# Reworked matmul tiling and issue order in the attention chunk loop: score products, carried-state numerators and value products

A Trainium2 kernel in raw Bass, reviewed for correctness before it was run.

## The reference

~~~python
import numpy as np
import jax
import jax.numpy as jnp
def _softmax(x, axis=-1):
    return jax.nn.softmax(x, axis=axis)
def _gelu(x):
    return jax.nn.gelu(x, approximate=True)
def _silu(x):
    return jax.nn.silu(x)
def _sigmoid(x):
    return jax.nn.sigmoid(x)
def _layernorm(x, axis=-1, eps=1e-05):
    m = jnp.mean(x, axis=axis, keepdims=True)
    v = jnp.var(x, axis=axis, keepdims=True)
    return (x - m) / jnp.sqrt(v + eps)
def _scatter_add(tgt, idx, src, axis=0):
    return tgt.at[idx].add(src)
def _segment_sum(src, seg, n):
    return jax.ops.segment_sum(src, seg, n)
kernel_name = 'mk_macaron_d1_jaxref_r4_82e7c3'
def setup_inputs(seed: int=0):
    np.random.seed(seed)
    _w = jnp.asarray
    def _L0_attn_setup():
        import jax, jax.numpy as jnp
        import numpy as np
        B, L, E, H = (1, 1024, 256, 16)
        D = E // H
        EPS = 1e-06
        key = jax.random.key(seed)
        k1, k2, k3 = jax.random.split(key, 3)
        x = jax.random.normal(k1, (B, L, E), dtype=jnp.float32)
        qkv_w = jax.random.normal(k2, (E, 3 * E), dtype=jnp.float32) / np.sqrt(E)
        qkv_b = jnp.zeros((3 * E,), dtype=jnp.float32)
        out_w = jax.random.normal(k3, (E, E), dtype=jnp.float32) / np.sqrt(E)
        out_b = jnp.zeros((E,), dtype=jnp.float32)
        return {'x': x, 'qkv_w': qkv_w, 'qkv_b': qkv_b, 'out_w': out_w, 'out_b': out_b}
    _L0_attn_in = _L0_attn_setup()
    def _L0_ffn_setup():
        import jax, jax.numpy as jnp
        import numpy as np
        DIM = 256
        HIDDEN = 768
        SCALE = 1.0 / 127.0
        def _dequant(w_int, dtype):
            return w_int.astype(dtype) * jnp.asarray(SCALE, dtype)
        key = jax.random.key(seed)
        k_x, k_g, k_u, k_d = jax.random.split(key, 4)
        x = jax.random.normal(k_x, (4, 512, DIM), dtype=jnp.float32)
        w_gate = jax.random.randint(k_g, (HIDDEN, DIM), -127, 128, dtype=jnp.int32)
        w_up = jax.random.randint(k_u, (HIDDEN, DIM), -127, 128, dtype=jnp.int32)
        w_down = jax.random.randint(k_d, (DIM, HIDDEN), -127, 128, dtype=jnp.int32)
        return {'x': x, 'w_gate': w_gate, 'w_up': w_up, 'w_down': w_down}
    _L0_ffn_in = _L0_ffn_setup()
    _d = {'L0_attn_x': _L0_attn_in['x'], 'L0_attn_qkv_w': _L0_attn_in['qkv_w'], 'L0_attn_qkv_b': _L0_attn_in['qkv_b'], 'L0_attn_out_w': _L0_attn_in['out_w'], 'L0_attn_out_b': _L0_attn_in['out_b'], 'L0_ffn_w_gate': _L0_ffn_in['w_gate'], 'L0_ffn_w_up': _L0_ffn_in['w_up'], 'L0_ffn_w_down': _L0_ffn_in['w_down']}
    _x0 = _d['L0_attn_x']
    _d['L0_attn_x'] = jax.random.normal(jax.random.fold_in(jax.random.key(seed), 1), (8, 1024, 256), dtype=_x0.dtype)
    del _x0
    return _d
def reference(L0_attn_x, L0_attn_qkv_w, L0_attn_qkv_b, L0_attn_out_w, L0_attn_out_b, L0_ffn_w_gate, L0_ffn_w_up, L0_ffn_w_down):
    def _L0_attn_ref(x, qkv_w, qkv_b, out_w, out_b):
        import jax, jax.numpy as jnp
        import numpy as np
        B, L, E, H = (1, 1024, 256, 16)
        D = E // H
        EPS = 1e-06
        b, l, e = x.shape
        qkv = x @ qkv_w + qkv_b
        q, k, v = jnp.split(qkv, 3, axis=-1)
        q = q.reshape(b, l, H, D).transpose(0, 2, 1, 3)
        k = k.reshape(b, l, H, D).transpose(0, 2, 1, 3)
        v = v.reshape(b, l, H, D).transpose(0, 2, 1, 3)
        q_prime = jax.nn.elu(q) + 1.0
        k_prime = jax.nn.elu(k) + 1.0
        kv_prod = jnp.einsum('bhld,bhle->bhlde', k_prime, v)
        kv_cumsum = jnp.cumsum(kv_prod, axis=2)
        context = jnp.einsum('bhld,bhlde->bhle', q_prime, kv_cumsum)
        k_cumsum = jnp.cumsum(k_prime, axis=2)
        norm = jnp.einsum('bhld,bhld->bhl', q_prime, k_cumsum)
        output = context / (norm[..., None] + EPS)
        output = output.transpose(0, 2, 1, 3).reshape(b, l, e)
        return output @ out_w + out_b
    def _L0_ffn_ref(x, w_gate, w_up, w_down):
        import jax, jax.numpy as jnp
        import numpy as np
        DIM = 256
        HIDDEN = 768
        SCALE = 1.0 / 127.0
        def _dequant(w_int, dtype):
            return w_int.astype(dtype) * jnp.asarray(SCALE, dtype)
        wg = _dequant(w_gate, x.dtype)
        wu = _dequant(w_up, x.dtype)
        wd = _dequant(w_down, x.dtype)
        gate = jnp.einsum('bsd,hd->bsh', x, wg)
        up = jnp.einsum('bsd,hd->bsh', x, wu)
        h = jax.nn.silu(gate) * up
        return jnp.einsum('bsh,dh->bsd', h, wd)
    x = L0_attn_x
    x = x + 0.5 * _L0_ffn_ref(_layernorm(x, axis=-1), L0_ffn_w_gate, L0_ffn_w_up, L0_ffn_w_down)
    x = x + _L0_attn_ref(_layernorm(x, axis=-1), L0_attn_qkv_w, L0_attn_qkv_b, L0_attn_out_w, L0_attn_out_b)
    x = x + 0.5 * _L0_ffn_ref(_layernorm(x, axis=-1), L0_ffn_w_gate, L0_ffn_w_up, L0_ffn_w_down)
    return x
_drawn_inputs = setup_inputs
def setup_inputs(seed=0):
    import zlib
    import numpy as np
    out = dict(_drawn_inputs(seed))
    spreads = {'L0_attn_qkv_b': (0.0, 2.0), 'L0_attn_out_b': (0.0, 2.0)}
    factors = {'L0_attn_qkv_w': 24.792, 'L0_attn_out_w': 8.0}
    for name, (base, spread) in spreads.items():
        noise = np.random.default_rng([zlib.crc32(name.encode()), seed]).standard_normal(out[name].shape)
        drawn = base * np.exp(spread * noise) if base else spread * noise
        out[name] = jnp.asarray(drawn.astype(out[name].dtype))
    for name, factor in factors.items():
        out[name] = (out[name] * factor).astype(out[name].dtype)
    return out
~~~

## The kernel before

This version passed the check below.

Parts that the change does not touch are left out, as marked.

~~~python
from contextlib import ExitStack
import concourse.bass as bass
from concourse import mybir
FP32 = mybir.dt.float32
FP16 = mybir.dt.float16
I32 = mybir.dt.int32
ALU = mybir.AluOpType
ACT = mybir.ActivationFunctionType
AX = mybir.AxisListType
P = 128
B, L, E, H = 8, 1024, 256, 16
D = E // H
F = 768
HALF = L // 2
T = HALF // P
KE = E // P
KF = F // P
ROWS = 2 * D
LN_EPS = 1e-5
DEN_EPS = 1e-6
W_SCALE = 1.0 / 127.0
XN_UP = 1024.0
H_UP = 0.5
W_UP = 1024.0
O_UP = 4.0
LIMITS = ((128.0, 0.0), (128.0, 0.0), (128.0, 0.0), (16.0, 2.0 ** -6), (16.0, 2.0 ** -6), (4096.0, 0.0))
NL = len(LIMITS)
BIG = 0
TR = 4
DOWN = 6
NUM = 6
STATE = 7
LAG = 2
NS = 2 * KF
N_LN = 6
N_GU = 4 * KF
N_DN = 8
N_CH = 2 * T
N_PROJ = 8
N_VP = 4
def build(nc, x, w_gate, w_up, w_down, w_qkv, b_cols, b_v, w_out, b_out, out):
    x_t = x.rearrange("b (h t p) e -> b h p t e", h=2, p=P)
    out_t = out.rearrange("b (h t p) e -> b h p t e", h=2, p=P)
    with ExitStack() as ctx:
        def sb(name, shape, dt=FP32):
            return ctx.enter_context(nc.sbuf_tensor(name, shape, dt))
        def sem(name):
            return ctx.enter_context(nc.semaphore(name))
        ps = ctx.enter_context(nc.psum_tensor("ps", [P, 8, 512], FP32))
        wg = sb("wg", [P, KE, F])
        wu = sb("wu", [P, KE, F])
        wd = sb("wd", [P, KF, E])
        wqkv = sb("wqkv", [P, KE, 3 * E])
        wo = sb("wo", [P, KE, E])
        bqk = sb("bqk", [P, 4])
        minus_bqk = sb("minus_bqk", [P, 4])
        bqk_up = sb("bqk_up", [P, 4])
        bv_row = sb("bv_row", [1, E])
        bo_row = sb("bo_row", [1, E])
        bv = sb("bv", [P, E])
        bo = sb("bo", [P, E])
        ident = sb("ident", [P, P])
        ident16 = sb("ident16", [P, P], FP16)
        causal = sb("causal", [P, P])
        same_head = sb("same_head", [P, P])
        parity = sb("parity", [P, 2])
        ones = sb("ones", [P, HALF])
        minus_half = sb("minus_half", [P, T])
        den_eps = sb("den_eps", [P, 1])
        wg16 = sb("wg16", [P, KE, F], FP16)
        wu16 = sb("wu16", [P, KE, F], FP16)
        wd16 = sb("wd16", [P, KF, E], FP16)
        wqkv16 = sb("wqkv16", [P, KE, 2, 3 * E], FP16)
        wo16 = sb("wo16", [P, KE, 2, E], FP16)
        absmax = sb("absmax", [P, NL])
        absmax_all = sb("absmax_all", [P, NL])
        upper = sb("upper", [1, NL])
        lower = sb("lower", [1, NL])
        below = sb("below", [1, NL])
        above = sb("above", [1, NL])
        within = sb("within", [1, NL])
        spare_exp = sb("spare_exp", [P, 1])
        spare = sb("spare", [P, 10])
        all_within = sb("all_within", [1, 1])
        use_split = sb("use_split", [1, 1], I32)
        xin = sb("xin", [P, 2, T, E])
        xr = sb("xr", [P, 2, T, E])
        xb = sb("xb", [P, 2, T, E])
        xn = sb("xn", [P, T, E])
        xn16 = sb("xn16", [P, T, 2, E], FP16)
        xT = sb("xT", [P, 2, KE, HALF])
        stats = sb("stats", [P, T, 6])
        mean2 = sb("mean2", [P, T])
        gap = sb("gap", [P, T])
        gap2 = sb("gap2", [P, T])
        dev = sb("dev", [P, T])
        mean = sb("mean", [P, T])
        var_eps = sb("var_eps", [P, T])
        rstd = sb("rstd", [P, T])
        silu = sb("silu", [P, 2, HALF])
        hT = sb("hT", [P, 2, KF, HALF])
        h32 = sb("h32", [P, 2, HALF])
        elu_m = sb("elu_m", [P, 2, HALF])
        elu_e = sb("elu_e", [P, 2, HALF])
        elu_r = sb("elu_r", [P, 2, HALF])
        kT = sb("kT", [P, KE, HALF])
        qT = sb("qT", [P, KE, HALF])
        qz = sb("qz", [P, KE, 2, HALF])
        kcum = sb("kcum", [P, 2, KE, HALF])
        z = sb("z", [P, KE, HALF])
        k_tok = sb("k_tok", [P, T, E])
        v_tok = sb("v_tok", [P, T, H, 2 * D])
        scores = sb("scores", [P, 4, KE, 2, P])
        state = sb("state", [P, KE, P])
        den = sb("den", [P, KE, HALF])
        rden = sb("rden", [P, KE, HALF])
        oT = sb("oT", [P, KE, HALF])
        o32 = sb("o32", [P, KE, HALF])
        xT16 = xT[:, :, :, :].bitcast(FP16).rearrange("p h k (s n) -> p h k s n", s=2)
        hT16 = hT[:, :, :, :].bitcast(FP16).rearrange("p h k (s n) -> p h k s n", s=2)
        oT16 = oT[:, :, :].bitcast(FP16).rearrange("p k (s n) -> p k s n", s=2)
        tr16 = ps[:, TR:TR + 2, :].bitcast(FP16).rearrange("p s (f n) -> p s f n", f=KE)
        ffn_w_loaded = [sem("w_gate_loaded"), sem("w_up_loaded"), sem("w_down_loaded")]
        att_w_loaded = [sem("w_qkv_loaded"), sem("w_out_loaded")]
        biases_loaded = sem("biases_loaded")
        ffn_w_ready = sem("ffn_w_ready")
        consts_ready = sem("consts_ready")
        setup_steps = sem("setup_steps")
# ... lines 129 to 159 left out
        dn_done = sem("dn_done")
        res_done = sem("res_done")
        xb_done = sem("xb_done")
        vp_done = sem("vp_done")
# ... lines 164 to 179 left out
        ku_done = sem("ku_done")
        state_done = sem("state_done")
        pv_done = sem("pv_done")
        o_done = sem("o_done")
        op_done = sem("op_done")
        res2_done = sem("res2_done")
        block = ctx.enter_context(nc.Block())
        def either(eng, program):
            eng.wait_ge(branch_ready, 1)
            split = eng.value_load(use_split[0:1, 0:1], min_val=0, max_val=1)
            with eng.If(split == 0):
                program(False)
            with eng.Else():
                program(True)
        def v_heads(t, f):
            return v_tok[:, t, f * 8:f * 8 + 8, 0:D]
# ... lines 196 to 200 left out
        def _(sp):
# ... lines 202 to 214 left out
            with sp.Fori(1, B) as b:
                for h in range(2):
                    sp.wait_ge(res_done, b * N_DN + (2 * h + 2 + 2 - N_DN))
                    sp.dma_start(xin[:, h], x_t[b, h]).then_inc(x_loaded[h], 16)
                for h in range(2):
                    sp.wait_ge(res_done, b * N_DN + (4 + 2 * h + 2 + 2 - N_DN))
                    sp.dma_start(out_t[b - 1, h], xr[:, h]).then_inc(x_stored[h], 16)
            sp.wait_ge(res_done, (B - 1) * N_DN + 2 + 2)
            sp.dma_start(xin[:, 0], x_t[B - 1, 0]).then_inc(x_loaded[0], 16)
            for h in range(2):
                sp.wait_ge(res_done, (B - 1) * N_DN + 4 + 2 * h + 2 + 2)
                sp.dma_start(out_t[B - 1, h], xr[:, h]).then_inc(x_stored[h], 16)
            for h in range(2):
                sp.wait_ge(x_stored[h], 16 * (B + 1))
        @block.gpsimd
        def _(pool):
# ... lines 231 to 249 left out
            def add_b_out(b, h):
                pool.wait_ge(res_done, b * N_DN + (2 * h + 2 + 2))
                nc.gpsimd.tensor_tensor(xb[:, h], xr[:, h], bo[:, :].unsqueeze(1).broadcast_to([P, T, E]),
                                        ALU.add).then_inc(xb_done, 1)
            def attention_in(b, h):
                for f in range(KE):
                    pool.wait_ge(kq_done, b * N_PROJ + (4 * h + f + 1 + 2))
                    for v in range(2):
                        last = nc.gpsimd.tensor_tensor(qz[:, f, v, :], qT[:, f, :],
                                                       parity[:, v:v + 1].broadcast_to([P, HALF]), ALU.mult)
                    last.then_inc(qz_done, 1)
                for f in range(KE):
                    pool.wait_ge(kcum_done, b * 4 + (2 * h + f + 1))
                    nc.gpsimd.tensor_tensor(z[:, f, :], qT[:, f, :], kcum[:, h, f, :], ALU.mult).then_inc(z_done, 1)
            def lo_of_h(split, b, ffn, tiles):
                if split:
# ... lines 266 to 269 left out
            def lo_of_o(split, b, h, chunks):
                if split:
                    for c in chunks:
                        tok = slice(c * P, c * P + P)
                        pool.wait_ge(o_hi_done, b * N_CH + (T * h + c + 1))
                        nc.gpsimd.tensor_tensor(oT16[:, :, 1, tok], o32[:, :, tok], oT16[:, :, 0, tok],
                                                ALU.subtract).then_inc(o_lo_done, 1)
            def program(split):
# ... lines 278 to 307 left out
        def _(act):
            def copy_xt(split, h, at):
                act.wait_ge(xt_done, at)
                if split:
                    nc.scalar.activation(xT16[:, h, :, 0, :], tr16[:, 0], ACT.Copy).then_inc(xt_copied, 1)
                else:
                    nc.scalar.activation(xT[:, h], ps[:, TR:TR + KE, :], ACT.Copy).then_inc(xt_copied, 1)
            def hi_of_xn(split, at):
# ... lines 316 to 323 left out
            def gate(split, b, ffn, tiles, xn_at=None, copy=None):
                c_gate = W_SCALE / XN_UP
                for s in tiles:
                    n = NS * ffn + s
                    act.wait_ge(gu_done, b * N_GU + (n + 1))
                    act.wait_ge(h_done, b * N_GU + (n - 1 + 2))
                    nc.scalar.activation(silu[:, s % 2, :], ps[:, BIG + 2 * (s % 2), :], ACT.Silu,
                                         scale=c_gate).then_inc(silu_done, 1)
                    if s == tiles[-1] and xn_at is not None:
# ... lines 333 to 336 left out
            def attention(split, b, h, next_h, next_ln):
                c_att = 1.0 / (XN_UP * (W_UP if split else 1.0))
                for j in range(4):
                    bias = bqk[:, j:j + 1]
# ... lines 341 to 343 left out
                    if j % 2 == 0:
                        nc.scalar.activation(elu_m[:, 0, :], ps[:, BIG + j, :], ACT.Relu, bias=minus_bias,
                                             scale=-c_att).then_inc(relu_done, 1)
                    else:
                        act.wait_ge(min_done, b * 4 + (2 * h + j // 2 + 1))
                    nc.scalar.activation(elu_r[:, j % 2, :], ps[:, BIG + j, :], ACT.Relu, bias=bias, scale=c_att)
                    if j % 2 == 0:
                        act.wait_ge(relu_done, b * 4 + (2 * h + j // 2 + 1))
                    nc.scalar.activation(elu_e[:, j % 2, :], elu_m[:, j % 2, :], ACT.Exp,
                                         scale=c_att if j % 2 else -1.0).then_inc(elu_done, 1)
                for i in range(2):
                    act.wait_ge(kt_done, b * N_VP + (2 * h + i + 1))
# ... lines 356 to 362 left out
                for c in range(T):
                    if c == 2:
                        copy_xt(split, next_h, next_ln)
                    if split:
                        tok = slice(c * P, c * P + P)
                        act.wait_ge(o_done, b * N_CH + (T * h + c + 1))
                        nc.scalar.activation(oT16[:, :, 0, tok], o32[:, :, tok], ACT.Copy).then_inc(o_hi_done, 1)
            def program(split):
                copy_xt(split, 0, 1)
# ... lines 372 to 393 left out
            float32_of(1, wu)
            hi_of_xn(True, 1)
            float32_of(2, wd)
            either(act, program)
        @block.vector
        def _(dve):
# ... lines 400 to 442 left out
            def gate_times_up(split, b, ffn, tiles):
                c_up = W_SCALE * (H_UP if split else 1.0) / XN_UP
                for s in tiles:
                    n = NS * ffn + s
                    dve.wait_ge(silu_done, b * N_GU + (n + 1))
                    if split:
                        dve.wait_ge(h_lo_done, b * N_GU + (n - 1 + 2))
                    nc.vector.scalar_tensor_tensor(out=h32[:, s % 2, :] if split else hT[:, s // KF, s % KF, :],
                                                   in0=ps[:, BIG + 2 * (s % 2) + 1, :],
                                                   scalar=c_up, in1=silu[:, s % 2, :],
                                                   op0=ALU.mult, op1=ALU.mult).then_inc(h_done, 1)
            def residual(split, b, ffn, h):
                c_down = 0.5 * W_SCALE / (H_UP if split else 1.0)
                if ffn == 0:
                    dve.wait_ge(x_stored[h], b * 16 + 16)
                for i in range(2):
                    src = (xr if ffn else xin)[:, h, 2 * i:2 * i + 2, :]
                    dve.wait_ge(dn_done, b * N_DN + (4 * ffn + 2 * h + i + 1))
                    nc.vector.scalar_tensor_tensor(out=xr[:, h, 2 * i:2 * i + 2, :],
                                                   in0=ps[:, DOWN + i, :].rearrange("p (t e) -> p t e", t=2),
                                                   scalar=c_down, in1=src,
                                                   op0=ALU.mult, op1=ALU.add).then_inc(res_done, 1)
            def min_of(b, h, j):
                dve.wait_ge(proj_done, b * N_PROJ + (4 * h + j + 1))
                nc.vector.tensor_scalar(elu_m[:, 1, :], ps[:, BIG + j, :], bqk_up[:, j:j + 1], 0.0,
                                        ALU.add, ALU.min).then_inc(min_done, 1)
            def q_or_k(b, h, tiles):
                for j in tiles:
                    dst = (qT, kT)[j // 2][:, j % 2, :]
                    dve.wait_ge(elu_done, b * N_PROJ + (4 * h + j + 1))
                    nc.vector.tensor_tensor(dst, elu_e[:, j % 2, :], elu_r[:, j % 2, :], ALU.add).then_inc(kq_done, 1)
            def v_bank(split, b, h, i):
                c_att = 1.0 / (XN_UP * (W_UP if split else 1.0))
                dve.wait_ge(vp_done, b * N_VP + (2 * h + i + 1))
                for t in (2 * i, 2 * i + 1):
# ... lines 478 to 489 left out
            def scan(b, h):
                for f in range(KE):
                    dve.wait_ge(kq_done, b * N_PROJ + (4 * h + 2 + f + 1 + 2))
                    if h:
                        dve.wait_ge(kcum_done, b * 4 + (f + 1))
                    nc.vector.tensor_tensor_scan(kcum[:, h, f, :], ones[:, :], kT[:, f, :],
                                                 kcum[:, 0, f, HALF - 1:HALF] if h else 0.0,
                                                 ALU.mult, ALU.add).then_inc(kcum_done, 1)
            def attention_chunks(split, b, h, ln, next_h):
                o = o32 if split else oT
                for c in range(T):
                    n = T * h + c
                    for i in range(2):
                        dve.wait_ge(s_done, b * 2 * N_CH + (2 * n + i + 1))
                        nc.vector.tensor_tensor(
                            scores[:, 2 * i:2 * i + 2].rearrange("p g f v q -> p (g f v) q"),
                            ps[:, BIG + 2 * i:BIG + 2 * i + 2, :].rearrange("p g (x q) -> p (g x) q", q=P),
                            causal[:, :].unsqueeze(1).broadcast_to([P, 8, P]), ALU.mult).then_inc(masked, 1)
                    if n < N_CH - 1:
                        dve.wait_ge(ku_done, b * (N_CH - 1) + (n + 1))
                        nc.vector.tensor_tensor(state[:, :, :],
                                                ps[:, STATE, 0:KE * P].rearrange("p (f e) -> p f e", f=KE),
                                                same_head[:, :].unsqueeze(1).broadcast_to([P, KE, P]),
                                                ALU.mult).then_inc(state_done, 1)
                    tok = slice(c * P, c * P + P)
                    if c == 0:
                        ln_apply(xr[:, next_h], ln, ln - 1)
# ... lines 517 to 519 left out
                    if c == 2:
                        lo_of_xt(split, next_h, ln)
                    nc.vector.reciprocal(rden[:, :, tok], den[:, :, tok]).then_inc(rden_done, 1)
                    dve.wait_ge(rden_done, b * N_CH + (n + 1))
                    dve.wait_ge(pv_done, b * N_CH + (n + 1))
                    nc.vector.scalar_tensor_tensor(out=o[:, :, tok],
                                                   in0=ps[:, NUM, 0:KE * P].rearrange("p (f q) -> p f q", f=KE),
                                                   scalar=O_UP if split else 1.0, in1=rden[:, :, tok],
                                                   op0=ALU.mult, op1=ALU.mult).then_inc(o_done, 1)
                if h:
                    nc.vector.memset(state[:, :, :], 0.0).then_inc(state_done, 1)
            def attention_residual(split, b, h):
                c_op = 1.0 / (O_UP * W_UP) if split else 1.0
                dve.wait_ge(xb_done, b * 2 + (h + 1))
                for i in range(2):
# ... lines 535 to 539 left out
            def own_residual(b, ffn, h):
                dve.wait_ge(res_done, b * N_DN + (4 * ffn + 2 * h + 2 + 2))
            nc.vector.memset(ones[:, :], 1.0).then_inc(setup_steps, 1)
            nc.vector.memset(state[:, :, :], 0.0).then_inc(state_done, 1)
            nc.vector.memset(v_tok[:, :, :, :], 0.0)
            for i, (most, fewest) in enumerate(LIMITS):
                nc.vector.memset(upper[:, i:i + 1], most)
                nc.vector.memset(lower[:, i:i + 1], fewest)
            for i, free in enumerate((h_done, h_lo_done, res_done, kq_done)):
                for j in range(2):
                    nc.vector.memset(spare[:, 2 * i + j:2 * i + j + 1], 0.0).then_inc(free, 1)
# ... lines 551 to 557 left out
            def largest(i, w):
                return nc.vector.tensor_reduce(absmax[:, i:i + 1], w, AX.XY if i < NL - 1 else AX.X, ALU.max,
                                               apply_absolute_value=True)
            dve.wait_ge(ffn_w_ready, 1)
            largest(0, wg[:, :, :])
# ... lines 563 to 570 left out
            nc.vector.tensor_scalar(wu16[:, :, :], wu[:, :, :], LIMITS[1][0], -LIMITS[1][0], ALU.min, ALU.max)
            lo_of_xn(True, 1)
            dve.wait_ge(bias_ready, 1)
            largest(NL - 1, bv[:, :])
# ... lines 575 to 590 left out
            def program(split):
                nc.vector.tensor_scalar(bqk_up[:, :], bqk[:, :], XN_UP * (W_UP if split else 1.0), None,
                                        ALU.mult).then_inc(bqk_up_ready, 1)
                dve.wait_ge(bqk_up_ready, 1)
# ... lines 595 to 639 left out
                    ln_stats(xr[:, 1], ln + 6)
                    gate_times_up(split, b, 1, range(2, 3))
                    ln_apply(xr[:, 1], ln + 6, ln + 5)
                    gate_times_up(split, b, 1, range(3, 4))
                    lo_of_xn(split, ln + 6)
                    gate_times_up(split, b, 1, range(4, 6))
                    lo_of_xt(split, 1, ln + 6)
                    gate_times_up(split, b, 1, range(6, 8))
                    residual(split, b, 1, 0)
                    ln_stats(xin[:, 0], ln + 7, (x_loaded[0], b * 16 + 32))
                    gate_times_up(split, b, 1, range(8, 9))
                    ln_apply(xin[:, 0], ln + 7, ln + 6)
                    gate_times_up(split, b, 1, range(9, 10))
                    lo_of_xn(split, ln + 7)
                    gate_times_up(split, b, 1, range(10, NS))
                    lo_of_xt(split, 0, ln + 7)
                    residual(split, b, 1, 1)
            either(dve, program)
        @block.tensor
        def _(pe):
            HI, LO = 0, 1
            def product(dst, terms):
                for i, (stationary, moving) in enumerate(terms):
                    last = nc.tensor.matmul(dst, stationary, moving, start=(i == 0), stop=(i == len(terms) - 1))
                return last
            def transpose_xn(split, at):
                if split:
                    pe.wait_ge(xn_lo_done, at)
                    for r in (HI, LO):
                        for f in range(KE):
                            for t in range(T):
                                last = nc.tensor.transpose(tr16[:, r, f, t * P:t * P + P],
                                                           xn16[:, t, r, f * P:f * P + P], ident16[:, :])
                else:
                    pe.wait_ge(xn_ready, at)
                    for f in range(KE):
                        for t in range(T):
                            last = nc.tensor.transpose(ps[:, TR + f, t * P:t * P + P],
                                                       xn[:, t, f * P:f * P + P], ident[:, :])
                last.then_inc(xt_done, 1)
            def wait_xt(split, at):
                pe.wait_ge(xt_copied, at)
                if split:
                    pe.wait_ge(xt_lo_done, at)
            def gate_up(split, b, ffn, s):
                h, m = divmod(s, KF)
                pe.wait_ge(h_done, b * N_GU + (NS * ffn + s - 1 + 2))
                cols = slice(m * P, m * P + P)
                for j in range(2):
                    if split:
                        w = (wg16, wu16)[j]
                        terms = [(w[:, k, cols], xT16[:, h, k, r, :]) for k in range(KE) for r in (HI, LO)]
                    else:
                        w = (wg, wu)[j]
                        terms = [(w[:, k, cols], xT[:, h, k, :]) for k in range(KE)]
                    last = product(ps[:, BIG + 2 * (s % 2) + j, :], terms)
                last.then_inc(gu_done, 1)
            def down(split, b, ffn, s):
                h, k = divmod(s, KF)
                if split and ffn == 0 and s == 0:
                    pe.wait_ge(wd16_ready, 1)
                pe.wait_ge(h_lo_done if split else h_done, b * N_GU + (NS * ffn + s + 1 + 2))
                for i in range(2):
                    if k == 0:
                        pe.wait_ge(res_done, b * N_DN + (4 * ffn + 2 * h + i - 1 + 2))
                    for t in (2 * i, 2 * i + 1):
                        tok = slice(t * P, t * P + P)
                        dst = ps[:, DOWN + i, (t % 2) * E:(t % 2) * E + E]
                        parts = [hT16[:, h, k, r, tok] for r in (HI, LO)] if split else [hT[:, h, k, tok]]
                        for r, part in enumerate(parts):
                            last = nc.tensor.matmul(dst, part, (wd16 if split else wd)[:, k, :],
                                                    start=(k == 0 and r == 0 and t % 2 == 0), stop=(k == KF - 1),
                                                    skip_group_check=True)
                    if k == KF - 1:
                        last.then_inc(dn_done, 1)
            pairs = ((HI, HI), (HI, LO), (LO, HI))
            def q_or_k(split, h, j):
                col = j * P
                if split:
                    terms = [(wqkv16[:, k, s, col:col + P], xT16[:, h, k, r, :])
                             for k in range(KE) for s, r in pairs]
                else:
                    terms = [(wqkv[:, k, col:col + P], xT[:, h, k, :]) for k in range(KE)]
                product(ps[:, BIG + j, :], terms).then_inc(proj_done, 1)
            def q_or_k_after_ffn(split, b):
                for j in range(4):
                    if j % 2 == 0:
                        pe.wait_ge(h_done, b * N_GU + (NS - LAG + j // 2 + 1 + 2))
                    q_or_k(split, 0, j)
                    if j == 0:
                        down(split, b, 0, NS - 1)
            def v_and_k(split, b, h):
                for i in range(2):
                    for t in (2 * i, 2 * i + 1):
                        tok = slice(t * P, t * P + P)
                        if split:
                            terms = [(xT16[:, h, k, s, tok], wqkv16[:, k, r, 2 * E:3 * E])
                                     for k in range(KE) for s, r in pairs]
                        else:
                            terms = [(xT[:, h, k, tok], wqkv[:, k, 2 * E:3 * E]) for k in range(KE)]
                        last = product(ps[:, TR + i, (t % 2) * E:(t % 2) * E + E], terms)
                    last.then_inc(vp_done, 1)
                pe.wait_ge(kq_done, b * N_PROJ + (4 * h + 4 + 2))
                for i in range(2):
                    pe.wait_ge(v_done, b * N_VP + (2 * h + i + 1))
                    for t in (2 * i, 2 * i + 1):
                        for f in range(KE):
                            last = nc.tensor.transpose(ps[:, TR + i, (t % 2) * E + f * P:(t % 2) * E + f * P + P],
                                                       kT[:, f, t * P:t * P + P], ident[:, :])
                    last.then_inc(kt_done, 1)
            def numerators_before(b, h, c):
                n = T * h + c
                pe.wait_ge(state_done, b * N_CH + (n + 1))
                if n == 0:
                    pe.wait_ge(res_done, b * N_DN + (4 + 2))
                else:
                    pe.wait_ge(o_done, b * N_CH + n)
                for f in range(KE):
                    nc.tensor.matmul(ps[:, NUM, f * P:f * P + P], state[:, f, :], qT[:, f, c * P:c * P + P],
                                     start=(f == 0), stop=False, skip_group_check=True)
            def chunks(split, b, h, next_ln):
                pe.wait_ge(qz_done, b * 4 + (2 * h + 2))
                for c in range(T):
                    n = T * h + c
                    tok = slice(c * P, c * P + P)
                    if c == 0:
                        numerators_before(b, h, c)
                    for i in range(2):
                        for f in range(KE):
                            for key in range(0, P, ROWS):
                                for g in (2 * i, 2 * i + 1):
                                    rows = slice(ROWS * g, ROWS * g + ROWS)
                                    last = nc.tensor.matmul(
                                        ps[key:key + ROWS, BIG + g, f * 2 * P:(f + 1) * 2 * P],
                                        kT[rows, f, c * P + key:c * P + key + ROWS], qz[rows, f, :, tok],
                                        start=True, stop=True)
                        last.then_inc(s_done, 1)
                    if c:
                        numerators_before(b, h, c)
                    if c == 0:
                        pe.wait_ge(ktok_done, b * N_VP + (2 * h + 2))
                    if n < N_CH - 1:
                        for f in range(KE):
                            last = nc.tensor.matmul(ps[:, STATE, f * P:f * P + P], k_tok[:, c, f * P:f * P + P],
                                                    v_heads(c, f), start=(n == 0 and f == 0), stop=True,
                                                    skip_group_check=True)
                        last.then_inc(ku_done, 1)
                    if c == 0:
                        pe.wait_ge(z_done, b * 4 + (2 * h + 2))
                        for f in range(KE):
                            last = nc.tensor.matmul(ps[:, TR + f, :], same_head[:, :], z[:, f, :],
                                                    start=True, stop=True)
                        last.then_inc(den_done, 1)
                    if c == 2:
                        pe.wait_ge(den_copied, b * 2 + (h + 1))
                        transpose_xn(split, next_ln)
                    for i in range(2):
                        pe.wait_ge(masked, b * 2 * N_CH + (2 * n + i + 1))
                        for f in range(KE):
                            for v in range(2):
                                for g in (2 * i, 2 * i + 1):
                                    last = nc.tensor.matmul(ps[ROWS * g:ROWS * g + ROWS, NUM, f * P:f * P + P],
                                                            v_padded(c, 8 * f + 2 * g + v),
                                                            scores[:, g, f, v, :], start=False, stop=True,
                                                            skip_group_check=True)
                    last.then_inc(pv_done, 1)
            def output(split, b, h):
                for i in range(2):
                    for t in (2 * i, 2 * i + 1):
                        tok = slice(t * P, t * P + P)
                        pe.wait_ge(o_lo_done if split else o_done, b * N_CH + (T * h + t + 1))
                        if split:
                            terms = [(oT16[:, f, s, tok], wo16[:, f, r, :]) for f in range(KE) for s, r in pairs]
                        else:
                            terms = [(oT[:, f, tok], wo[:, f, :]) for f in range(KE)]
                        last = product(ps[:, TR + i, (t % 2) * E:(t % 2) * E + E], terms)
                    last.then_inc(op_done, 1)
            pe.wait_ge(biases_loaded, 16 * 3)
            pe.wait_ge(setup_steps, 1)
            nc.tensor.matmul(ps[:, TR, 0:E], ones[0:1, 0:P], bv_row[:, :], start=True, stop=True)
            nc.tensor.matmul(ps[:, TR, E:2 * E], ones[0:1, 0:P], bo_row[:, :], start=True,
                             stop=True).then_inc(bias_rows_done, 1)
            def program(split):
                if split:
                    pe.wait_ge(wg16_ready, 1)
                transpose_xn(split, 1)
                with pe.Fori(0, B) as b:
                    ln = b * N_LN
                    wait_xt(split, ln + 1)
                    for s in range(NS):
                        if s == KF:
                            wait_xt(split, ln + 2)
                        gate_up(split, b, 0, s)
                        if s == 4:
                            transpose_xn(split, ln + 2)
                        if s >= LAG:
                            down(split, b, 0, s - LAG)
                    transpose_xn(split, ln + 3)
                    down(split, b, 0, NS - 2)
                    wait_xt(split, ln + 3)
                    if split:
                        pe.wait_ge(split_ready, 1)
                    q_or_k_after_ffn(split, b)
                    v_and_k(split, b, 0)
                    chunks(split, b, 0, ln + 4)
                    wait_xt(split, ln + 4)
                    q_or_k(split, 1, 0)
                    q_or_k(split, 1, 1)
                    output(split, b, 0)
                    q_or_k(split, 1, 2)
                    q_or_k(split, 1, 3)
                    pe.wait_ge(res2_done, b * 4 + 2)
                    v_and_k(split, b, 1)
                    chunks(split, b, 1, ln + 5)
                    wait_xt(split, ln + 5)
                    for s in range(NS):
                        if s == KF:
                            wait_xt(split, ln + 6)
                        gate_up(split, b, 1, s)
                        if s == 1:
                            output(split, b, 1)
                        if s == 5:
                            transpose_xn(split, ln + 6)
                        if s >= LAG:
                            down(split, b, 1, s - LAG)
                    down(split, b, 1, NS - 2)
                    transpose_xn(split, ln + 7)
                    down(split, b, 1, NS - 1)
            either(pe, program)
_OUT = ((B, L, E), "float32")
def kernel(**inputs):
    import numpy as np
    import concourse.bacc as bacc
    from concourse.bass_utils import run_bass_kernel_spmd
    a = {k: np.asarray(v) for k, v in inputs.items()}
    bias = a["L0_attn_qkv_b"]
    arrays = {
        "x": a["L0_attn_x"],
        "w_gate": a["L0_ffn_w_gate"].T,
        "w_up": a["L0_ffn_w_up"].T,
        "w_down": a["L0_ffn_w_down"].T,
        "w_qkv": a["L0_attn_qkv_w"],
        "b_cols": bias[:2 * E].reshape(4, P).T,
        "b_v": bias[2 * E:].reshape(1, E),
        "w_out": a["L0_attn_out_w"],
        "b_out": a["L0_attn_out_b"].reshape(1, E),
    }
    arrays = {k: np.ascontiguousarray(v) for k, v in arrays.items()}
    nc = bacc.Bacc("TRN2", target_bir_lowering=False, num_devices=1)
    args = [nc.dram_tensor(k, v.shape, mybir.dt.from_np(v.dtype), kind="ExternalInput").ap()
            for k, v in arrays.items()]
    args.append(nc.dram_tensor("out", _OUT[0], mybir.dt.from_np(np.dtype(_OUT[1])), kind="ExternalOutput").ap())
    build(nc, *args)
    r = run_bass_kernel_spmd(nc, [arrays], core_ids=[0])
    return r.results[0]["out"]
~~~

## The change

Each score product is now issued as one matmul of 32 contraction rows by 128 keys, instead of four matmuls of 32 keys each. This cuts the score instructions per chunk from 32 to 8. The carried-state numerator product always follows the scores of its chunk, so the helper and its special case for the first chunk go away. The value products walk the head group outermost, so matmuls into one column tile come one after another.

~~~diff
--- before.py
+++ after.py
@@ -14,9 +14,8 @@
 HALF = L // 2
 T = HALF // P
 KE = E // P
 KF = F // P
-ROWS = 2 * D
 LN_EPS = 1e-5
 DEN_EPS = 1e-6
 W_SCALE = 1.0 / 127.0
 XN_UP = 1024.0
@@ -746,37 +745,29 @@
                         for f in range(KE):
                             last = nc.tensor.transpose(ps[:, TR + i, (t % 2) * E + f * P:(t % 2) * E + f * P + P],
                                                        kT[:, f, t * P:t * P + P], ident[:, :])
                     last.then_inc(kt_done, 1)
-            def numerators_before(b, h, c):
-                n = T * h + c
-                pe.wait_ge(state_done, b * N_CH + (n + 1))
-                if n == 0:
-                    pe.wait_ge(res_done, b * N_DN + (4 + 2))
-                else:
-                    pe.wait_ge(o_done, b * N_CH + n)
-                for f in range(KE):
-                    nc.tensor.matmul(ps[:, NUM, f * P:f * P + P], state[:, f, :], qT[:, f, c * P:c * P + P],
-                                     start=(f == 0), stop=False, skip_group_check=True)
             def chunks(split, b, h, next_ln):
                 pe.wait_ge(qz_done, b * 4 + (2 * h + 2))
                 for c in range(T):
                     n = T * h + c
                     tok = slice(c * P, c * P + P)
-                    if c == 0:
-                        numerators_before(b, h, c)
                     for i in range(2):
                         for f in range(KE):
-                            for key in range(0, P, ROWS):
-                                for g in (2 * i, 2 * i + 1):
-                                    rows = slice(ROWS * g, ROWS * g + ROWS)
-                                    last = nc.tensor.matmul(
-                                        ps[key:key + ROWS, BIG + g, f * 2 * P:(f + 1) * 2 * P],
-                                        kT[rows, f, c * P + key:c * P + key + ROWS], qz[rows, f, :, tok],
-                                        start=True, stop=True)
+                            for g in (2 * i, 2 * i + 1):
+                                rows = slice(32 * g, 32 * g + 32)
+                                last = nc.tensor.matmul(ps[:, BIG + g, f * 2 * P:(f + 1) * 2 * P],
+                                                        kT[rows, f, tok], qz[rows, f, :, tok],
+                                                        start=True, stop=True)
                         last.then_inc(s_done, 1)
-                    if c:
-                        numerators_before(b, h, c)
+                    pe.wait_ge(state_done, b * N_CH + (n + 1))
+                    if n == 0:
+                        pe.wait_ge(res_done, b * N_DN + (4 + 2))
+                    else:
+                        pe.wait_ge(o_done, b * N_CH + n)
+                    for f in range(KE):
+                        nc.tensor.matmul(ps[:, NUM, f * P:f * P + P], state[:, f, :], qT[:, f, tok],
+                                         start=(f == 0), stop=False, skip_group_check=True)
                     if c == 0:
                         pe.wait_ge(ktok_done, b * N_VP + (2 * h + 2))
                     if n < N_CH - 1:
                         for f in range(KE):
@@ -794,12 +785,12 @@
                         pe.wait_ge(den_copied, b * 2 + (h + 1))
                         transpose_xn(split, next_ln)
                     for i in range(2):
                         pe.wait_ge(masked, b * 2 * N_CH + (2 * n + i + 1))
-                        for f in range(KE):
-                            for v in range(2):
-                                for g in (2 * i, 2 * i + 1):
-                                    last = nc.tensor.matmul(ps[ROWS * g:ROWS * g + ROWS, NUM, f * P:f * P + P],
+                        for g in (2 * i, 2 * i + 1):
+                            for f in range(KE):
+                                for v in range(2):
+                                    last = nc.tensor.matmul(ps[32 * g:32 * g + 32, NUM, f * P:f * P + P],
                                                             v_padded(c, 8 * f + 2 * g + v),
                                                             scores[:, g, f, v, :], start=False, stop=True,
                                                             skip_group_check=True)
                     last.then_inc(pv_done, 1)
~~~

## The check

The check is the build for the chip, then a run in the instruction-level simulator with its race detector on. The run must end, and the outputs must be finite and agree with the reference within bounds. The ways it can end:

A. it passes
B. a data race: two accesses to the same memory (SBUF, PSUM or DRAM) that nothing orders, a PSUM bank conflict among them
C. a semaphore race: a wait that different increments can meet, or an increment or clear that is not ordered with a wait and can change what the wait sees
D. deadlock or hang: instructions wait on each other for ever, whether the build finds the cycle, the simulator stops, or the run times out
E. NaN or inf turns up in an output or on the way
F. wrong values: finite, but they differ from the reference by more than the check allows
G. a read of memory that was never written or still holds another tile's data, or an access out of bounds
H. the build refuses the kernel: no space, an operand or instruction that the hardware rules do not allow, or a check of the builder such as low-precision accumulation
I. the chip stops the program with an error

## The review, before the run

**Score shapes.** The stationary operand `kT[rows, f, tok]` is [32, 128] and the moving operand `qz[rows, f, :, tok]` is [32, 2, 128]. The output `ps[:, BIG + g, f * 2 * P:(f + 1) * 2 * P]` is [128, 256]. The old loop put keys `c*P+key .. +32` in partitions `key .. +32`; one slice `tok` over 128 partitions gives the same layout. Each bank's 512 columns are filled by f = 0 and 1, so the mask reads only written data.

**Row tiles and banks.** Row tile g starts at partition 0, 32, 64 or 96 and writes only bank g. The Trainium skill's page on PSUM says that different row tiles writing one bank and quadrant collide. Here concurrent row tiles always target different banks. The two f matmuls of one g share a row tile and run in order. Row position 96 was already in use, and 128 output columns from 32 rows is ordinary row tiling.

**Written bits.** `start=True` for f=1 clears the bits of f=0 in the same bank. Nothing accumulates there, and the old code did the same per quadrant. Bank 6 (NUM) is opened by `start=(f == 0)` on the state product over all quadrants. Its f=1 half then overwrites cleared columns, and every value product adds with `start=False`. Moving g outward in the value loop does not change which terms reach an element. For each f, v=0 still precedes v=1.

**Moved waits (least trusted place).** At c == 0, the waits on `state_done`, `res_done` and `o_done` used to come before the scores. The scores now run ahead of them.
- The scores touch banks 0–3, `kT` and `qz`.
- `kT`, and the ACT and DVE reads of banks 0–3, are covered by `pe.wait_ge(kq_done, b * N_PROJ + (4 * h + 4 + 2))` in `v_and_k`. With two spare increments, that means all four projections of this half have been added.
- `min_of` reaches that wait through `min_done`, then `elu_done`, then `kq_done`.
- `qz` is covered by `qz_done >= b*4 + 2h + 2`.
- Banks 6 and 7 still hold FFN results that `residual` reads. They are first written by the state product, after `res_done >= 8b + 6` (2 spare plus 4), and then by the `ku_done` product, later in PE order.

**Did DVE depend on the old order through `s_done`?** After `s_done` it reads banks 0–3 and writes `scores`. Its next step waits for `ku_done`, which still follows PE's `state_done` and `res_done` waits. The write of `state` and the `ln_apply` of `xr` come after that wait.

**Counts.**
- `s_done`: two per chunk, 16 per batch, against `b * 2 * N_CH + 2n + i + 1`.
- `state_done`: 1 at setup, then 7 multiplies and one memset per batch, which is 8. For n=0, b=1 the wait is for 9, which is 1 + 8.
- `ku_done`: 7 per batch. `pv_done`: 8 per batch. Neither changed.

**Reuse in flight.** Scores of c+1 overwrite banks 0–3 only after both `masked` waits of chunk c. DVE rewrites `scores` only after the next `s_done`, which follows the value products in PE order. `qT`, `kT` and `qz` of the next half depend on projections issued after `chunks` returns.

**Deadlock.** PE's waits move later past an increment and none is added. For c > 0 the order is unchanged.

**Completion.** `last` is the final matmul of each group. The Trainium skill's TensorE page says that matmuls complete in program order, so one increment covers the group.

**Numerics.** Each score is the same fp32 contraction over 32 rows. Sums in bank 6 keep their order per element.

**Name removal.** `ROWS` disappears. Every visible use is removed with the key loop or replaced with 32, which equals 2·D. A use in an omitted line, such as `v_padded`, would fail at build. The visible code writes `2 * D` in the `v_tok` declaration, so this is a small risk.

A 94%, B 2%, C 0.5%, D 0.5%, E 0.3%, F 1%, G 0.4%, H 1%, I 0.3%

Forecast: A.

## The result

The version passed the check.

## Which parts matter

Each of these was run through the same check:

- the change without its part at lines 18 to 18 (from `ROWS = 2 * D`) of the kernel before: passed the check
- the change without its part at lines 750 to 759 (from `def numerators_before(b, h, c):`) of the kernel before: passed the check

## Why

The full change passed. The two partial runs say little about the matmuls. One leaves `ROWS = 2 * D` defined. The other leaves `numerators_before` defined while both of its calls are gone. Both remainders pass, so those two deletions are inert. The rewritten loops were tested only together, so the rest rests on the code.

**Scores before the waits.** For c > 0 the scores already came before the numerator waits. Only c == 0 changes, which is n = 0 and n = 4. The scores write banks 0 to 3 and read `kT` and `qz`. `v_and_k` precedes them on PE and waits `kq_done, b * N_PROJ + (4 * h + 4 + 2)`. That count needs all four sums of the half, and each sum follows an `elu_done` that comes after the ACT reads of its bank. `qz` is covered by `pe.wait_ge(qz_done, b * 4 + (2 * h + 2))`.

**Banks 6 and 7.** `residual` reads these as `DOWN + i`. The state product is the first attention write to bank 6, and it still follows `pe.wait_ge(res_done, b * N_DN + (4 + 2))`. That is two spare increments plus the four residuals of the first FFN. The `ku_done` product writes bank 7 later in PE order. Placing the state product ahead of that wait would have removed the printed guard on bank 6.

**`state`.** PE reads `state` in the numerator product, before the matmuls that raise `ku_done`. For n below 7, DVE rewrites `state` after the `ku_done` wait of that chunk; the memset that ends a batch comes after the `pv_done` wait of n = 7. The two moved cases are both below n = 7, so this wait exists in each. Moving the numerator product past the `ku_done` increment would have left that rewrite unordered with the read.

**Written bits of bank 6.** The state product has `start=(f == 0)` and covers 128 partitions. The value products have `start=False` and come later on PE. Putting the state product after them would have cleared the bits and overwritten their sums. Taking g outermost leaves v = 0 before v = 1 for each output element.

**Score layout.** The old loop put keys `c * P + key` onward in partitions `key` onward. `kT[rows, f, tok]` places the same 128 keys on the same 128 partitions. Shortening the key slice and the output's partitions to 32 would have left partitions without scores that the mask reads. Row tile g still writes only bank `BIG + g`, so the two g of a pair never share a bank.

**Deadlock.** At c == 0 the waits now follow two `s_done` increments, and no wait was added. DVE can mask earlier, but it then needs `ku_done`, which PE raises after the moved waits.

**The name.** The full version built without `ROWS`, so no line executed at build still needs it.

**Not settled.** The moved waits, the single score matmul and the new value order were not run separately. Whether another wait in the lines left out would also guard bank 6 is not shown. Any gain in speed was not run.

## On a chip

The Trainium skill's PSUM page says that on silicon two row tiles writing one bank and quadrant at once, or two engines there at once, raise an error or give wrong data. The code keeps row tiles on separate banks and holds the cross-engine waits, but real overlap and timing on a chip were not run.

## The review in hindsight

The forecast was right. The deciding step was to ask which memory the scores touch once they run ahead of the waits. Banks 0 to 3, `kT` and `qz` have their own orders, while the chunk loop's first writes to banks 6 and 7 come behind the `res_done` wait.

The step "Its next step waits for `ku_done`" holds only while `if n < N_CH - 1:` is true. The review did not say that the moved cases are n = 0 and n = 4, both below 7. It also wrote that the waits move "past an increment"; at c == 0 they move past two, one for each i. Neither slip changes the result.

Its remaining doubt, a use of `ROWS` in a line left out, is answered by the full version building and passing.

## What to carry to other kernels

When work moves ahead of a wait, list the memory that work touches and find another line that orders each item. Then check that the accesses the wait really guards still come after it.
When matmul order changes in a shared PSUM bank, confirm that the `start` matmul still comes first for the sums it opens, that no other `start` comes there before they are complete, and that row tiles which can overlap do not write one bank and quadrant.
A partial run that only keeps an unused definition says nothing about the rewritten loop beyond what the full run says.
